# GQA cross-attention with pipelined engines: set-up of constants on the Pool engine, reordered with semaphore waits

A Trainium2 kernel in raw Bass, reviewed for correctness before it was run.

## The reference

~~~python
import numpy as np
import jax
import jax.numpy as jnp
def _softmax(x, axis=-1):
    return jax.nn.softmax(x, axis=axis)
def _gelu(x):
    return jax.nn.gelu(x, approximate=True)
def _silu(x):
    return jax.nn.silu(x)
def _sigmoid(x):
    return jax.nn.sigmoid(x)
def _layernorm(x, axis=-1, eps=1e-05):
    m = jnp.mean(x, axis=axis, keepdims=True)
    v = jnp.var(x, axis=axis, keepdims=True)
    return (x - m) / jnp.sqrt(v + eps)
def _scatter_add(tgt, idx, src, axis=0):
    return tgt.at[idx].add(src)
def _segment_sum(src, seg, n):
    return jax.ops.segment_sum(src, seg, n)
kernel_name = 'mk_xattn_seq_d1_seqx_r4_2ed9c6'
def setup_inputs(seed: int=0):
    np.random.seed(seed)
    _w = jnp.asarray
    def _rec_inputs():
        import jax
        import jax.numpy as jnp
        _rk = jax.random.key(seed)
        x = 7.22e-05 + 1 * jax.random.normal(jax.random.fold_in(_rk, 1), (16, 256, 512), jnp.float32)
        _lenS = 256 - jax.random.randint(jax.random.fold_in(_rk, 7), (16,), 0, max(1, 256 // 4) + 1, jnp.int32)
        _lenS2 = 256 - jax.random.randint(jax.random.fold_in(_rk, 8), (16,), 0, max(1, 256 // 4) + 1, jnp.int32)
        _ctx_2048P = jax.random.normal(jax.random.fold_in(_rk, 11), (16, 16, 512), jnp.float32)
        _ctx_2048c = jax.random.dirichlet(jax.random.fold_in(_rk, 511), 0.3 * jnp.ones((16,), jnp.float32), (16, 256))
        _ctx_2048t = jnp.einsum('bsk,bkd->bsd', _ctx_2048c, _ctx_2048P)
        _ctx_2048t = _ctx_2048t * jax.lax.rsqrt(jnp.mean(jnp.square(_ctx_2048t)) + 1e-12) * 0.953939
        ctx_2048 = 4.13588e-05 + 0.999923 * (_ctx_2048t + 0.3 * jax.random.normal(jax.random.fold_in(_rk, 611), (16, 256, 512), jnp.float32))
        _validS = jnp.arange(256)[None, :] < _lenS[:, None]
        _validS2 = jnp.arange(256)[None, :] < _lenS2[:, None]
        _causal = jnp.tril(jnp.ones((256, 256), dtype=bool))
        mask_Bx1xSxS2_ff0 = jnp.where(jnp.ones((16, 1, 256, 256), dtype=bool), 0.0, -1000000000.0).astype(jnp.float32)
        return (x, ctx_2048, mask_Bx1xSxS2_ff0)
    x, ctx_2048, mask_Bx1xSxS2_ff0 = _rec_inputs()
    def _L0_xattn_setup():
        import jax, jax.numpy as jnp
        import numpy as np
        H = 512
        NH = 32
        KVH = 8
        HD = H // NH
        GROUPS = NH // KVH
        EPS = 1e-06
        B, L, S = (4, 256, 256)
        def _gqa_forward(hidden_state, encoder_hidden_state, encoder_attention_mask, Wq, bq, Wk, bk, Wv, bv, Wo, bo, gamma, beta):
            b, l, _ = hidden_state.shape
            s = encoder_hidden_state.shape[1]
            q = hidden_state @ Wq + bq
            k = encoder_hidden_state @ Wk + bk
            v = encoder_hidden_state @ Wv + bv
            q = q.reshape(b, l, KVH, GROUPS, HD).transpose(0, 2, 3, 1, 4)
            k = k.reshape(b, s, KVH, HD).transpose(0, 2, 1, 3)
            v = v.reshape(b, s, KVH, HD).transpose(0, 2, 1, 3)
            scale = 1.0 / jnp.sqrt(jnp.asarray(HD, q.dtype))
            scores = jnp.einsum('bkgld,bksd->bkgls', q, k) * scale
            scores = scores + encoder_attention_mask[:, :, None, :, :]
            attn = jax.nn.softmax(scores, axis=-1)
            out = jnp.einsum('bkgls,bksd->bkgld', attn, v)
            out = out.transpose(0, 3, 1, 2, 4).reshape(b, l, H)
            out = out @ Wo + bo
            x = out + hidden_state
            mu = jnp.mean(x, axis=-1, keepdims=True)
            var = jnp.var(x, axis=-1, keepdims=True)
            return (x - mu) * jax.lax.rsqrt(var + EPS) * gamma + beta
        key = jax.random.key(seed)
        ks = jax.random.split(key, 12)
        sd = 0.02
        return {'hidden_state': jax.random.normal(ks[0], (B, L, H), jnp.float32), 'encoder_hidden_state': jax.random.normal(ks[1], (B, S, H), jnp.float32), 'encoder_attention_mask': jnp.zeros((B, 1, L, S), jnp.float32), 'Wq': jax.random.normal(ks[2], (H, H), jnp.float32) * sd, 'bq': jnp.zeros((H,), jnp.float32), 'Wk': jax.random.normal(ks[3], (H, KVH * HD), jnp.float32) * sd, 'bk': jnp.zeros((KVH * HD,), jnp.float32), 'Wv': jax.random.normal(ks[4], (H, KVH * HD), jnp.float32) * sd, 'bv': jnp.zeros((KVH * HD,), jnp.float32), 'Wo': jax.random.normal(ks[5], (H, H), jnp.float32) * sd, 'bo': jnp.zeros((H,), jnp.float32), 'gamma': jnp.ones((H,), jnp.float32), 'beta': jnp.zeros((H,), jnp.float32)}
    _L0_xattn_all = _L0_xattn_setup()
    _L0_xattn_in = {k: v for k, v in _L0_xattn_all.items() if k in ('Wq', 'bq', 'Wk', 'bk', 'Wv', 'bv', 'Wo', 'bo', 'gamma', 'beta')}
    del _L0_xattn_all
    return {'x': x, 'ctx_2048': ctx_2048, 'mask_Bx1xSxS2_ff0': mask_Bx1xSxS2_ff0, 'L0_xattn_Wq': _L0_xattn_in['Wq'], 'L0_xattn_bq': _L0_xattn_in['bq'], 'L0_xattn_Wk': _L0_xattn_in['Wk'], 'L0_xattn_bk': _L0_xattn_in['bk'], 'L0_xattn_Wv': _L0_xattn_in['Wv'], 'L0_xattn_bv': _L0_xattn_in['bv'], 'L0_xattn_Wo': _L0_xattn_in['Wo'], 'L0_xattn_bo': _L0_xattn_in['bo'], 'L0_xattn_gamma': _L0_xattn_in['gamma'], 'L0_xattn_beta': _L0_xattn_in['beta']}
def reference(x, ctx_2048, mask_Bx1xSxS2_ff0, L0_xattn_Wq, L0_xattn_bq, L0_xattn_Wk, L0_xattn_bk, L0_xattn_Wv, L0_xattn_bv, L0_xattn_Wo, L0_xattn_bo, L0_xattn_gamma, L0_xattn_beta):
    import jax
    import jax.numpy as jnp
    def _L0_xattn_ref(hidden_state, encoder_hidden_state, encoder_attention_mask, Wq, bq, Wk, bk, Wv, bv, Wo, bo, gamma, beta):
        import jax, jax.numpy as jnp
        import numpy as np
        H = 512
        NH = 32
        KVH = 8
        HD = H // NH
        GROUPS = NH // KVH
        EPS = 1e-06
        B, L, S = (4, 256, 256)
        def _gqa_forward(hidden_state, encoder_hidden_state, encoder_attention_mask, Wq, bq, Wk, bk, Wv, bv, Wo, bo, gamma, beta):
            b, l, _ = hidden_state.shape
            s = encoder_hidden_state.shape[1]
            q = hidden_state @ Wq + bq
            k = encoder_hidden_state @ Wk + bk
            v = encoder_hidden_state @ Wv + bv
            q = q.reshape(b, l, KVH, GROUPS, HD).transpose(0, 2, 3, 1, 4)
            k = k.reshape(b, s, KVH, HD).transpose(0, 2, 1, 3)
            v = v.reshape(b, s, KVH, HD).transpose(0, 2, 1, 3)
            scale = 1.0 / jnp.sqrt(jnp.asarray(HD, q.dtype))
            scores = jnp.einsum('bkgld,bksd->bkgls', q, k) * scale
            scores = scores + encoder_attention_mask[:, :, None, :, :]
            attn = jax.nn.softmax(scores, axis=-1)
            out = jnp.einsum('bkgls,bksd->bkgld', attn, v)
            out = out.transpose(0, 3, 1, 2, 4).reshape(b, l, H)
            out = out @ Wo + bo
            x = out + hidden_state
            mu = jnp.mean(x, axis=-1, keepdims=True)
            var = jnp.var(x, axis=-1, keepdims=True)
            return (x - mu) * jax.lax.rsqrt(var + EPS) * gamma + beta
        return _gqa_forward(hidden_state, encoder_hidden_state, encoder_attention_mask, Wq, bq, Wk, bk, Wv, bv, Wo, bo, gamma, beta)
    x = _L0_xattn_ref(x, ctx_2048, mask_Bx1xSxS2_ff0, L0_xattn_Wq, L0_xattn_bq, L0_xattn_Wk, L0_xattn_bk, L0_xattn_Wv, L0_xattn_bv, L0_xattn_Wo, L0_xattn_bo, L0_xattn_gamma, L0_xattn_beta)
    return x
_drawn_inputs = setup_inputs
def setup_inputs(seed=0):
    import zlib
    import numpy as np
    out = dict(_drawn_inputs(seed))
    spreads = {'L0_xattn_bq': (0.0, 0.8),
     'L0_xattn_bk': (0.0, 0.8),
     'L0_xattn_bv': (0.0, 0.1),
     'L0_xattn_bo': (0.0, 0.1),
     'L0_xattn_gamma': (1.0, 0.2),
     'L0_xattn_beta': (0.0, 0.1)}
    factors = {'L0_xattn_Wq': 7.578, 'L0_xattn_Wk': 7.452}
    for name, (base, spread) in spreads.items():
        noise = np.random.default_rng([zlib.crc32(name.encode()), seed]).standard_normal(out[name].shape)
        drawn = base * np.exp(spread * noise) if base else spread * noise
        out[name] = jnp.asarray(drawn.astype(out[name].dtype))
    for name, factor in factors.items():
        out[name] = (out[name] * factor).astype(out[name].dtype)
    return out
~~~

## The kernel before

This version failed with a data race:

~~~text
RaceCondition: Serialization hazard (Pool instruction with Q7 core 6 writing SBUF partitions 96-111 then Pool instruction with Q7 core 0 writing SBUF partitions 96-111): the earlier instruction is Pool instruction #11 and engine Pool is only synchronized with Pool instructions through #8 when the current instruction issues; two Q7 cores both reading, or both writing, the same 16 SBUF partitions at the same time can corrupt data and hang the Pool engine (seen on trn2 hardware). Make the Pool engine wait for the earlier instruction's completion before it issues the current one.
Earlier instruction:
I-518 :  PL Memset out=[dt.float32@power_set:[[2, 128], [1, 2]]] mode=Const constant=3204448256  update:S[consts]++1
Current instruction:
I-519 :  PL Memset out=[dt.bfloat16@k_stack0_set+196608:[[2048, 3], [1, 2048]]] mode=Const constant=16256  update:S[consts]++1
~~~

~~~python
from contextlib import ExitStack
import concourse.bass as bass
from concourse import mybir
F32 = mybir.dt.float32
F32R = mybir.dt.float32r
BF16 = mybir.dt.bfloat16
I32 = mybir.dt.int32
ALU = mybir.AluOpType
ACT = mybir.ActivationFunctionType
AX = mybir.AxisListType
P = 128
HD = 16
KVH = 8
GROUPS = 4
NH = KVH * GROUPS
EPS = 1e-6
SCALE = 0.25
PAIRS = [(0, 0), (1, 0), (2, 0), (0, 1), (1, 1), (0, 2)]
PARTS = 3
STACK = HD * len(PAIRS)
MROWS = STACK + PARTS
SLOTS = NH
QUADS = 8
GRPS = 4
PV_LAG = 5
AUX = {0: "x2", 1: "x3", 3: "k", 4: "v", 5: "vturn", 6: "q0", 7: "q1", 9: "q2", 10: "q3",
       12: "y0a", 13: "y0b", 15: "y1a", 16: "y1b", 28: "mturn"}
MAX_SLOTS = 26
def max_tiles(s):
    def until(n):
        return min(NH, -(-NH * n // MAX_SLOTS))
    return range(until(s), until(s + 1))
def due(eng, sem, count):
    if not isinstance(count, int) or count > 0:
        eng.wait_ge(sem, count)
def build(nc, x, ctx_in, mask, w_q, b_q, w_k, b_k, w_v, b_v, w_o, b_o, gamma, beta, out):
    NB, L, H = x.shape
    S = ctx_in.shape[1]
    LT, ST = L // P, S // P
    CH = H // P
    assert (LT, ST, CH, L, S) == (2, 2, 4, 256, 256) and NB % 2 == 0 and NB >= 6
    with ExitStack() as stack:
        def sb(name, shape, dt=F32):
            return stack.enter_context(nc.sbuf_tensor(name, shape, dt))
        def sem(name):
            return stack.enter_context(nc.semaphore(name))
        wq = [sb(f"wq_{n}", [P, CH, H], F32R) for n in "hl"]
        wo = [sb(f"wo_{n}", [P, CH, H], F32R) for n in "hl"]
        wk = [sb(f"wk_{n}", [P, CH, P], F32R) for n in "hl"]
        wv = [sb(f"wv_{n}", [P, CH, P], F32R) for n in "hl"]
        bias_q, bias_k, bias_v = sb("bias_q", [P, CH]), sb("bias_k", [P, 1]), sb("bias_v", [P, 1])
        gamma_row, beta_row, bo_row = sb("gamma_row", [P, H]), sb("beta_row", [P, H]), sb("bo_row", [P, H])
        ident, ident16 = sb("ident", [P, P]), sb("ident16", [P, P], BF16)
        ones = sb("ones", [P, 1])
        x_in, c_in = sb("x_in", [P, LT, H]), sb("c_in", [P, ST, H])
        turned = [[sb(f"{a}T_{n}", [P, CH, L], F32R) for n in "hl"] for a in "xc"]
        k_parts = sb("k_parts", [P, PARTS, S], BF16)
        k_rest = sb("k_rest", [P, S])
        q_parts = [sb(f"q_parts{h}", [P, PARTS, 2, L], BF16) for h in range(2)]
        q_rest = sb("q_rest", [P, 2, 2, L])
        v_rows = [sb(f"v_rows{u}", [P, S]) for u in range(2)]
        q_stack = [sb(f"q_stack{u}", [P, NH, L], BF16) for u in range(2)]
        k_stack = [sb(f"k_stack{u}", [P, KVH, S], BF16) for u in range(2)]
        v_ones = [sb(f"v_ones{u}", [P, ST, KVH, 2 * HD]) for u in range(2)]
        neg_max = sb("neg_max", [P, LT, GROUPS, KVH])
        neg_max_rest = sb("neg_max_rest", [P, LT * GROUPS, KVH])
        max_parts = sb("max_parts", [P, LT, GROUPS, PARTS, KVH], BF16)
        max_rows = sb("max_rows", [PARTS * KVH, GROUPS * L], BF16)
        probs = sb("probs", [P, 8, 512])
        sums_t = sb("sums_t", [P, 512])
        recip = sb("recip", [P, 16])
        attn_t = sb("attn_t", [P, 256])
        attn = [sb(f"attn{i}", [P, L]) for i in range(2)]
        attn_parts = [[sb(f"attn_{n}{u}", [P, GRPS, L], F32R) for n in "hl"] for u in range(2)]
        resid = sb("resid", [P, LT, H])
        normed = sb("normed", [P, LT, H])
        stats, mean_var = sb("stats", [P, LT, 6]), sb("mean_var", [P, LT, 2])
        rstd, shift, power = sb("rstd", [P, LT]), sb("shift", [P, LT]), sb("power", [P, LT])
        scan = sb("scan", [P, 4])
        flag = sb("flag", [1, 1], I32)
        mask_in = sb("mask_in", [P, LT, S])
        mask_t = [sb(f"mask_t{u}", [P, ST, L]) for u in range(2)]
        s1_bank = [stack.enter_context(nc.psum_tensor(f"s1_bank{i}", [P, 512], F32)) for i in range(2)]
        s2_bank = [stack.enter_context(nc.psum_tensor(f"s2_bank{i}", [P, 512], F32)) for i in range(2)]
        sum_bank = stack.enter_context(nc.psum_tensor("sum_bank", [P, 512], F32))
        bank = {n: stack.enter_context(nc.psum_tensor(f"bank_{n}", [P, 512], F32)) for n in "abc"}
        turn_bank = {0: bank["a"], 1: bank["b"], 2: bank["c"], 3: bank["a"]}
        q_bank = {0: bank["a"], 1: bank["b"]}
        y_bank = {0: bank["c"], 1: bank["a"]}
        q_scratch = nc.dram_tensor("q_scratch", [2, PARTS * 2, P, L], BF16)
        k_scratch = nc.dram_tensor("k_scratch", [PARTS, P, S], BF16)
        w_in = [sem(f"w_in{i}") for i in range(4)]
        rows_in = sem("rows_in")
        mask_scan_in = sem("mask_scan_in")
        x_loaded, c_loaded, resid_loaded = sem("x_loaded"), sem("c_loaded"), sem("resid_loaded")
        mask_loaded = sem("mask_loaded")
        k_out = sem("k_out")
        q_out = [sem(f"q_out{h}") for h in range(2)]
        stacked = [sem(f"stacked{h}") for h in range(2)]
        max_in = sem("max_in")
        y_out = sem("y_out")
        consts = sem("consts")
        w_high, w_low = sem("w_high"), sem("w_low")
        bias_scaled = sem("bias_scaled")
        scanned, nonzero, flag_sum, flag_set = sem("scanned"), sem("nonzero"), sem("flag_sum"), sem("flag_set")
        turned_pe, proj_pe, vturn_pe = sem("turned_pe"), sem("proj_pe"), sem("vturn_pe")
        s1_ready, mturn_pe, s2_ready = sem("s1_ready"), sem("mturn_pe"), sem("s2_ready")
        pv_done, y_ready = sem("pv_done"), sem("y_ready")
        turned_high, proj_high, v_ready = sem("turned_high"), sem("proj_high"), sem("v_ready")
        max_rows_ready, exp_done, normed_act = sem("max_rows_ready"), sem("exp_done"), sem("normed_act")
        turned_low, rest_done, s1_used, max_split = sem("turned_low"), sem("rest_done"), sem("s1_used"), sem("max_split")
        sums_turned, recip_done, attn_scaled, attn_back = (sem(n) for n in ("sums_turned", "recip_done", "attn_scaled", "attn_back"))
        resid_added, norm_stats = sem("resid_added"), sem("norm_stats")
        s1_masked, s2_masked, mask_turned = sem("s1_masked"), sem("s2_masked"), sem("mask_turned")
        parts_mid, parts_done = sem("parts_mid"), sem("parts_done")
        attn_high, attn_low = sem("attn_high"), sem("attn_low")
        norm_factors = sem("norm_factors")
        resid_biased, gamma_done, out_ready = sem("resid_biased"), sem("gamma_done"), sem("out_ready")
        block = stack.enter_context(nc.Block())
        STEPS_BEFORE = range(-2, 1)
        LOOP_START, LOOP_END = 1, NB - 4
        STEPS_AFTER = range(NB - 3, NB + 1)
        def stages(t):
            if not isinstance(t, int):
                return True, True, True, True
            return 0 <= t + 2 < NB, 0 <= t + 1 < NB, 0 <= t < NB, 0 <= t - 1 < NB
        stage_wq = probs[:, 0:CH, :]
        stage_wo = probs[:, CH:2 * CH, :]
        stage_wk = resid[:, 0, :].rearrange("p (c n) -> p c n", c=CH)
        stage_wv = resid[:, 1, :].rearrange("p (c n) -> p c n", c=CH)
        scan_cols = NB * L * S // P // 2
        scan_part = [q_stack[i][:, :, :].rearrange("p h l -> p (h l)").bitcast(F32)[:, 0:scan_cols] for i in range(2)]
        @block.sync
        def _(sp):
            def rows(ap):
                return ap.rearrange("(t p) d -> p t d", p=P)
            def stack_half(b_parity, half):
                for j, (qp, kp) in enumerate(PAIRS):
                    sp.dma_start(q_stack[b_parity][HD * j:HD * (j + 1), 16 * half:16 * (half + 1), :],
                                 q_scratch[half, 2 * qp:2 * qp + 2].rearrange("m (h d) l -> d (m h) l", d=HD)).then_inc(stacked[half], 16)
                    sp.dma_start(k_stack[b_parity][HD * j:HD * (j + 1), 4 * half:4 * (half + 1), :],
                                 k_scratch[kp, 64 * half:64 * (half + 1)].rearrange("(h d) l -> d h l", d=HD)).then_inc(stacked[half], 16)
            def step(t, par, general):
                project, maxima, attend, output = stages(t)
                if maxima and general is not None:
                    with sp.If(general != 0):
                        due(sp, mask_turned, t + 1)
                        sp.dma_start(mask_in[:, :, :], rows(mask[t + 1, 0])).then_inc(mask_loaded, 16)
                if maxima:
                    due(sp, s2_ready, SLOTS * t)
                    sp.wait_ge(q_out[1], 16 * (t + 2))
                    sp.wait_ge(k_out, 16 * (t + 2))
                    stack_half(1 - par, 1)
                if output:
                    sp.wait_ge(w_low, 4)
                    due(sp, normed_act, 2 * (t - 1))
                    sp.dma_start(resid[:, :, :], rows(x[t - 1])).then_inc(resid_loaded, 16)
                if project:
                    b2 = t + 2
                    if not isinstance(t, int) or t + 3 < NB:
                        sp.wait_ge(turned_pe, 4 * b2 + 2)
                        sp.dma_start(x_in[:, :, :], rows(x[t + 3])).then_inc(x_loaded, 16)
                        sp.wait_ge(turned_pe, 4 * b2 + 4)
                        sp.dma_start(c_in[:, :, :], rows(ctx_in[t + 3])).then_inc(c_loaded, 16)
                    sp.wait_ge(parts_done, 3 * b2 + 1)
                    for h in range(2):
                        due(sp, stacked[h], 192 * b2)
                    sp.dma_start(k_scratch.rearrange("m p l -> p m l"), k_parts[:, :, :]).then_inc(k_out, 16)
                    sp.wait_ge(parts_done, 3 * b2 + 2)
                    sp.dma_start(q_scratch[0].rearrange("m p l -> p m l"),
                                 q_parts[0][:, :, :, :].rearrange("p a m l -> p (a m) l")).then_inc(q_out[0], 16)
                    sp.wait_ge(parts_done, 3 * b2 + 3)
                    sp.dma_start(q_scratch[1].rearrange("m p l -> p m l"),
                                 q_parts[1][:, :, :, :].rearrange("p a m l -> p (a m) l")).then_inc(q_out[1], 16)
                    sp.wait_ge(k_out, 16 * (b2 + 1))
                    sp.wait_ge(q_out[0], 16 * (b2 + 1))
                    due(sp, s2_ready, SLOTS * t + SLOTS // 2)
                    if isinstance(t, int) and t < 0:
                        sp.wait_ge(scanned, t + 3)
                    stack_half(par, 0)
                if output:
                    sp.wait_ge(out_ready, 2 * t)
                    sp.dma_start(rows(out[t - 1]), normed[:, :, :]).then_inc(y_out, 16)
                if maxima:
                    sp.wait_ge(max_rows_ready, t + 2)
                    for part in range(PARTS):
                        sp.dma_start(q_stack[1 - par][STACK + part:STACK + part + 1, :, :].rearrange("o (k g) l -> o k (g l)", k=KVH),
                                     max_rows[part * KVH:(part + 1) * KVH, :]).then_inc(max_in, 16)
            sp.dma_start(x_in[:, :, :], rows(x[0])).then_inc(x_loaded, 16)
            sp.dma_start(c_in[:, :, :], rows(ctx_in[0])).then_inc(c_loaded, 16)
            for w, staged, s in ((w_k, stage_wk, w_in[1]), (w_v, stage_wv, w_in[2]), (w_q, stage_wq, w_in[0])):
                sp.dma_start(staged, w.rearrange("(c p) n -> p c n", p=P)).then_inc(s, 16)
            with nc.allow_non_contiguous_dma("biases, once"):
                sp.dma_start(bias_q[:, :], b_q.rearrange("(m p) -> p m", p=P)).then_inc(rows_in, 16)
                sp.dma_start(bias_k[:, :], b_k.rearrange("(p o) -> p o", o=1)).then_inc(rows_in, 16)
                sp.dma_start(bias_v[:, :], b_v.rearrange("(p o) -> p o", o=1)).then_inc(rows_in, 16)
            whole = mask.rearrange("b o l s -> (b o l s)").rearrange("(i p n) -> i p n", i=2, p=P)
            for i in range(2):
                sp.dma_start(scan_part[i], whole[i]).then_inc(mask_scan_in, 16)
            sp.dma_start(stage_wo, w_o.rearrange("(c p) n -> p c n", p=P)).then_inc(w_in[3], 16)
            for row, src in ((gamma_row, gamma), (beta_row, beta), (bo_row, b_o)):
                sp.dma_start(row[:, :], src.partition_broadcast(P)).then_inc(rows_in, 16)
            step(-2, 0, None)
            sp.wait_ge(flag_set, 1)
            general = sp.value_load(flag[0:1, 0:1], min_val=0, max_val=1)
            for t in STEPS_BEFORE[1:]:
                step(t, t % 2, general)
            with sp.Fori(LOOP_START, LOOP_END, 2) as t:
                step(t, 1, general)
                step(t + 1, 0, general)
            for t in STEPS_AFTER:
                step(t, t % 2, general)
            sp.wait_ge(y_out, 16 * NB)
        @block.gpsimd
        def _(pool):
            for i, m in enumerate((ident, ident16)):
                nc.gpsimd.memset(m[:, :], 0.0).then_inc(consts, 1)
                pool.wait_ge(consts, 2 * i + 1)
                nc.gpsimd.affine_select(out=m[:, :], in_=m[:, :], compare_op=ALU.not_equal, fill=1.0, base=0,
                                        pattern=[[-1, P]], channel_multiplier=1).then_inc(consts, 1)
            nc.gpsimd.memset(ones[:, :], 1.0).then_inc(consts, 1)
            nc.gpsimd.memset(power[:, :], -0.5).then_inc(consts, 1)
            for u in range(2):
                nc.gpsimd.memset(k_stack[u][STACK:MROWS, :, :], 1.0).then_inc(consts, 1)
                nc.gpsimd.memset(v_ones[u][:, :, :, HD:2 * HD], 1.0).then_inc(consts, 1)
            def split_parts(b2, n, first, parts, rest):
                pool.wait_ge(rest_done, 3 * b2 + n + 1)
                due(pool, k_out if n == 0 else q_out[n - 1], 16 * b2)
                nc.gpsimd.tensor_copy(parts(1), rest).then_inc(parts_mid, 1)
                pool.wait_ge(parts_mid, 3 * b2 + n + 1)
                nc.gpsimd.tensor_tensor(parts(2), rest, parts(1), ALU.subtract).then_inc(parts_done, 1)
            def split_attn(b, par, grp):
                pool.wait_ge(attn_back, 4 * b + grp + 1)
                if grp == 0:
                    due(pool, y_ready, 2 * (b - 1))
                high, low = (attn_parts[par][i][:, grp, :] for i in range(2))
                nc.gpsimd.tensor_copy(high, attn[grp % 2][:, :]).then_inc(attn_high, 1)
                pool.wait_ge(attn_high, 4 * b + grp + 1)
                nc.gpsimd.tensor_tensor(low, attn[grp % 2][:, :], high.bitcast(F32), ALU.subtract).then_inc(attn_low, 1)
            def norm_scale(b):
                pool.wait_ge(norm_stats, 4 * b + 4)
                nc.gpsimd.tensor_scalar(rstd[:, :], mean_var[:, :, 1], EPS, None, ALU.add).then_inc(norm_factors, 1)
                pool.wait_ge(norm_factors, 4 * b + 1)
                nc.gpsimd.tensor_tensor(rstd[:, :], rstd[:, :], power[:, :], ALU.pow).then_inc(norm_factors, 1)
                pool.wait_ge(norm_factors, 4 * b + 2)
                nc.gpsimd.tensor_tensor(shift[:, :], mean_var[:, :, 0], rstd[:, :], ALU.mult).then_inc(norm_factors, 1)
                pool.wait_ge(norm_factors, 4 * b + 3)
                nc.gpsimd.tensor_scalar(shift[:, :], shift[:, :], -1.0, None, ALU.mult).then_inc(norm_factors, 1)
            def gamma_beta(b, lt):
                pool.wait_ge(normed_act, 2 * b + lt + 1)
                nc.gpsimd.tensor_tensor(normed[:, lt, :], normed[:, lt, :], gamma_row[:, :], ALU.mult).then_inc(gamma_done, 1)
                pool.wait_ge(gamma_done, 2 * b + lt + 1)
                nc.gpsimd.tensor_tensor(normed[:, lt, :], normed[:, lt, :], beta_row[:, :], ALU.add).then_inc(out_ready, 1)
            def step(t, par):
                project, maxima, attend, output = stages(t)
                if output:
                    split_attn(t - 1, 1 - par, 3)
                    pool.wait_ge(rows_in, 96)
                    pool.wait_ge(resid_loaded, 16 * t)
                    nc.gpsimd.tensor_tensor(resid[:, :, :], resid[:, :, :], bo_row[:, :].unsqueeze(1).broadcast_to([P, LT, H]),
                                            ALU.add).then_inc(resid_biased, 1)
                if project:
                    split_parts(t + 2, 0, True, lambda i: k_parts[:, i, :], k_rest[:, :])
                    split_parts(t + 2, 1, False, lambda i: q_parts[0][:, i, :, :], q_rest[:, 0, :, :])
                if attend:
                    split_attn(t, par, 0)
                if project:
                    split_parts(t + 2, 2, False, lambda i: q_parts[1][:, i, :, :], q_rest[:, 1, :, :])
                if output:
                    norm_scale(t - 1)
                    gamma_beta(t - 1, 0)
                if attend:
                    split_attn(t, par, 1)
                if output:
                    gamma_beta(t - 1, 1)
                if attend:
                    split_attn(t, par, 2)
            for t in STEPS_BEFORE:
                step(t, t % 2)
            with pool.Fori(LOOP_START, LOOP_END, 2) as t:
                step(t, 1)
                step(t + 1, 0)
            for t in STEPS_AFTER:
                step(t, t % 2)
        @block.tensor
        def _(pe):
            def turn(t, i):
                b2, src = t + 2, (x_in, c_in)[i // 2]
                if i == 0:
                    pe.wait_ge(x_loaded, 16 * (b2 + 1))
                    due(pe, resid_added, 2 * (t - 1))
                    due(pe, rest_done, 3 * b2)
                if i == 1:
                    due(pe, max_rows_ready, t + 1)
                if i == 2:
                    pe.wait_ge(c_loaded, 16 * (b2 + 1))
                    due(pe, v_ready, t + 1)
                if i == 3:
                    pe.wait_ge(turned_low, 4 * b2 + 1)
                for c in range(2):
                    for lt in range(LT):
                        f = 2 * (i % 2) + c
                        last = nc.tensor.transpose(turn_bank[i][:, c * L + lt * P:c * L + (lt + 1) * P],
                                                   src[:, lt, f * P:(f + 1) * P], ident[:, :])
                last.then_inc(turned_pe, 1)
            def project_rows(dst, w, cols, src, inc=None):
                for c in range(CH):
                    for a, b in ((0, 0), (0, 1), (1, 0)):
                        last = nc.tensor.matmul(dst, w[a][:, c, cols], src[b][:, c, :],
                                                start=(c == 0 and (a, b) == (0, 0)), stop=(c == CH - 1 and a == 1))
                if inc is not None:
                    last.then_inc(inc, 1)
            def y_half(b, par, lt, part):
                if part == 0:
                    pe.wait_ge(attn_low, 4 * (b + 1))
                    if lt == 0:
                        pe.wait_ge(w_low, 4)
                for c in range(2 * part, 2 * part + 2):
                    for m, n in ((0, 0), (0, 1), (1, 0)):
                        last = nc.tensor.matmul(y_bank[lt][:, :], attn_parts[par][m][:, c, lt * P:(lt + 1) * P], wo[n][:, c, :],
                                                start=(c == 0 and (m, n) == (0, 0)), stop=(c == CH - 1 and m == 1))
                if part == 1:
                    last.then_inc(y_ready, 1)
            def scores_for_max(b, par, head):
                if head % 16 == 0:
                    pe.wait_ge(stacked[head // 16], 192 * (b + 1))
                if not isinstance(b, int) or b > 0 or head >= 2:
                    pe.wait_ge(s1_used, NH * b + head - 1)
                for lt in range(LT):
                    last = nc.tensor.matmul(s1_bank[head % 2][:, lt * S:(lt + 1) * S],
                                            q_stack[par][0:STACK, head, lt * P:(lt + 1) * P],
                                            k_stack[par][0:STACK, head // GROUPS, :], start=True, stop=True)
                last.then_inc(s1_ready, 1)
            def scores(b, par, j):
                grp, st, kv, pair = j // 8, j // 4 % 2, j // 2 % 2, j % 2
                kvh = 2 * grp + kv
                head = kvh * GROUPS + 2 * pair
                if j == 0:
                    pe.wait_ge(max_in, 48 * (b + 1))
                if not isinstance(b, int) or b > 0 or j >= 2:
                    pe.wait_ge(exp_done, SLOTS * b + j - 1)
                nc.tensor.matmul(s2_bank[j % 2][:, :], k_stack[par][0:MROWS, kvh, st * P:(st + 1) * P],
                                 q_stack[par][0:MROWS, head:head + 2, :], start=True, stop=True).then_inc(s2_ready, 1)
            def weighted_sums(b, par, q):
                grp, st = q // 2, q % 2
                pe.wait_ge(exp_done, SLOTS * b + 4 * q + 4)
                if q == 0:
                    pe.wait_ge(v_ready, b + 1)
                if st == 0:
                    due(pe, sums_turned, 4 * b + grp)
                for c in range(4):
                    last = nc.tensor.matmul(sum_bank[32 * c:32 * (c + 1), :], v_ones[par][:, st, 2 * grp + c // 2, :],
                                            probs[:, 4 * (q % 2) + c, :], start=(st == 0), stop=(st == 1))
                last.then_inc(pv_done, 1)
            def aux(t, par, what):
                project, maxima, attend, output = stages(t)
                b2 = t + 2
                if what in ("x2", "x3") and project:
                    turn(t, int(what[1]))
                if what == "k" and project:
                    pe.wait_ge(turned_low, 4 * b2 + 4)
                    project_rows(bank["b"][:, 0:S], wk, slice(0, P), turned[1])
                if what == "v" and project:
                    project_rows(bank["b"][:, S:2 * S], wv, slice(0, P), turned[1], proj_pe)
                if what == "vturn" and maxima:
                    if project:
                        pe.wait_ge(turned_low, 4 * b2 + 3)
                    else:
                        pe.wait_ge(resid_added, 2 * (t - 1))
                    pe.wait_ge(proj_high, 3 * (t + 1) + 1)
                    for st in range(ST):
                        last = nc.tensor.transpose(bank["c"][:, st * P:(st + 1) * P],
                                                   v_rows[1 - par][:, st * P:(st + 1) * P], ident[:, :])
                    last.then_inc(vturn_pe, 1)
                if what in ("q0", "q1", "q2", "q3") and project:
                    m = int(what[1])
                    if m == 2:
                        pe.wait_ge(rest_done, 3 * b2 + 1)
                    project_rows(q_bank[m // 2][:, m % 2 * L:(m % 2 + 1) * L], wq, slice(m * P, (m + 1) * P), turned[0],
                                 proj_pe if m % 2 else None)
                if what[0] == "y" and output:
                    lt, part = int(what[1]), "ab".index(what[2])
                    if part == 0 and lt == 0:
                        if maxima:
                            pe.wait_ge(v_ready, t + 2)
                        elif not isinstance(t, int) or t > 1:
                            pe.wait_ge(resid_added, 2 * (t - 1))
                    if part == 0 and lt == 1:
                        if project:
                            pe.wait_ge(rest_done, 3 * b2 + 2)
                        else:
                            pe.wait_ge(resid_added, 2 * (t - 1))
                    y_half(t - 1, 1 - par, lt, part)
                if what == "mturn" and maxima:
                    if project:
                        pe.wait_ge(rest_done, 3 * b2 + 3)
                    else:
                        pe.wait_ge(max_rows_ready, t + 1)
                    pe.wait_ge(max_split, 4 * (t + 2))
                    rows = bank["b"][:, :].bitcast(BF16)
                    for g in range(GROUPS):
                        for lt in range(LT):
                            last = nc.tensor.transpose(rows[0:PARTS * KVH, g * L + lt * P:g * L + (lt + 1) * P],
                                                       max_parts[:, lt, g, :, :].rearrange("p a k -> p (a k)"), ident16[:, :])
                    last.then_inc(mturn_pe, 1)
            def step(t, par):
                project, maxima, attend, output = stages(t)
                if project:
                    turn(t, 0)
                    turn(t, 1)
                if output:
                    weighted_sums(t - 1, 1 - par, QUADS - 1)
                for s in range(SLOTS):
                    if attend:
                        scores(t, par, s)
                    if maxima:
                        for head in max_tiles(s):
                            scores_for_max(t + 1, 1 - par, head)
                    if attend and s >= PV_LAG and (s - PV_LAG) % 4 == 0:
                        weighted_sums(t, par, (s - PV_LAG) // 4)
                    if s in AUX:
                        if isinstance(t, int) and t == -2 and AUX[s] in ("k", "v", "q0"):
                            pe.wait_ge(w_low, {"k": 1, "v": 2, "q0": 3}[AUX[s]])
                        aux(t, par, AUX[s])
            pe.wait_ge(consts, 10)
            step(-2, 0)
            pe.wait_ge(nonzero, 1)
            nc.tensor.matmul(s1_bank[0][0:1, 0:1], scan[:, 3:4], ones[:, :], start=True, stop=True).then_inc(flag_sum, 1)
            pe.wait_ge(flag_set, 1)
            for t in STEPS_BEFORE[1:]:
                step(t, t % 2)
            with pe.Fori(LOOP_START, LOOP_END, 2) as t:
                step(t, 1)
                step(t + 1, 0)
            for t in STEPS_AFTER:
                step(t, t % 2)
        @block.scalar
        def _(act):
            def turned_to_parts(t, i):
                act.wait_ge(turned_pe, 4 * (t + 2) + i + 1)
                if i == 0:
                    due(act, proj_pe, 3 * (t + 2))
                nc.scalar.activation(turned[i // 2][0][:, 2 * (i % 2):2 * (i % 2) + 2, :],
                                     turn_bank[i][:, :].rearrange("p (c l) -> p c l", c=2), ACT.Copy).then_inc(turned_high, 1)
            def step(t, par, general):
                project, maxima, attend, output = stages(t)
                b2 = t + 2
                if project:
                    turned_to_parts(t, 0)
                    turned_to_parts(t, 1)
                for s in range(SLOTS):
                    if attend:
                        act.wait_ge(s2_masked if general else s2_ready, SLOTS * t + s + 1)
                        if s % 4 == 0:
                            due(act, pv_done, QUADS * t + s // 4 - 1)
                        nc.scalar.activation(probs[:, s % 8, :], s2_bank[s % 2][:, :], ACT.Exp).then_inc(exp_done, 1)
                    what = AUX.get(s)
                    if what in ("x2", "x3") and project:
                        turned_to_parts(t, int(what[1]))
                    if what == "v" and project:
                        act.wait_ge(proj_pe, 3 * b2 + 1)
                        due(act, k_out, 16 * b2)
                        nc.scalar.activation(k_parts[:, 0, :], bank["b"][:, 0:S], ACT.Identity, bias=bias_k[:, 0:1])
                        due(act, vturn_pe, b2 - 1)
                        nc.scalar.activation(v_rows[par][:, :], bank["b"][:, S:2 * S], ACT.Identity,
                                             bias=bias_v[:, 0:1]).then_inc(proj_high, 1)
                    if what == "vturn" and maxima:
                        act.wait_ge(vturn_pe, t + 2)
                        due(act, pv_done, QUADS * t)
                        nc.scalar.activation(v_ones[1 - par][:, :, :, 0:HD],
                                             bank["c"][:, 0:S].rearrange("p (s k d) -> p s k d", s=ST, k=KVH),
                                             ACT.Copy).then_inc(v_ready, 1)
                    if what in ("q1", "q3") and project:
                        half = int(what[1]) // 2
                        act.wait_ge(proj_pe, 3 * b2 + 2 + half)
                        due(act, q_out[half], 16 * b2)
                        for m in range(2):
                            last = nc.scalar.activation(q_parts[half][:, 0, m, :], q_bank[half][:, m * L:(m + 1) * L],
                                                        ACT.Identity, bias=bias_q[:, 2 * half + m:2 * half + m + 1])
                        last.then_inc(proj_high, 1)
                    if s in NORM_SLOTS and output:
                        lt = NORM_SLOTS.index(s)
                        act.wait_ge(norm_factors, 4 * t)
                        if lt == 0:
                            due(act, y_out, 16 * (t - 1))
                        nc.scalar.activation(normed[:, lt, :], resid[:, lt, :], ACT.Identity, bias=shift[:, lt:lt + 1],
                                             scale=rstd[:, lt:lt + 1]).then_inc(normed_act, 1)
                    if what == "mturn" and maxima:
                        act.wait_ge(mturn_pe, t + 2)
                        due(act, max_in, 48 * (t + 1))
                        nc.scalar.activation(max_rows[:, :], bank["b"][:, :].bitcast(BF16)[0:PARTS * KVH, :],
                                             ACT.Copy).then_inc(max_rows_ready, 1)
            act.wait_ge(rows_in, 48)
            nc.scalar.activation(bias_q[:, :], bias_q[:, :], ACT.Copy, scale=SCALE).then_inc(bias_scaled, 1)
            for i, (staged, w, scale) in enumerate(((stage_wk, wk, 1.0), (stage_wv, wv, 1.0), (stage_wq, wq, SCALE), (stage_wo, wo, 1.0))):
                if i < 3:
                    act.wait_ge(w_in[(1, 2, 0)[i]], 16)
                    nc.scalar.activation(w[0][:, :, :], staged, ACT.Copy, scale=scale).then_inc(w_high, 1)
            act.wait_ge(bias_scaled, 1)
            step(-2, 0, False)
            act.wait_ge(w_in[3], 16)
            nc.scalar.activation(wo[0][:, :, :], stage_wo, ACT.Copy).then_inc(w_high, 1)
            act.wait_ge(w_low, 4)
            act.wait_ge(flag_set, 1)
            flagged = act.value_load(flag[0:1, 0:1], min_val=0, max_val=1)
            def steps(general):
                for t in STEPS_BEFORE[1:]:
                    step(t, t % 2, general)
                with act.Fori(LOOP_START, LOOP_END, 2) as t:
                    step(t, 1, general)
                    step(t + 1, 0, general)
                for t in STEPS_AFTER:
                    step(t, t % 2, general)
            with act.If(flagged != 0):
                steps(True)
            with act.Else():
                steps(False)
        @block.vector
        def _(dve):
            def turned_to_parts(t, i):
                n = 4 * (t + 2) + i + 1
                dve.wait_ge(turned_high, n)
                cols = slice(2 * (i % 2), 2 * (i % 2) + 2)
                high, low = turned[i // 2]
                nc.vector.tensor_tensor(low[:, cols, :], turn_bank[i][:, :].rearrange("p (c l) -> p c l", c=2),
                                        high[:, cols, :].bitcast(F32), ALU.subtract).then_inc(turned_low, 1)
            def take_max(b, par, head, general):
                tile = s1_bank[head % 2][:, :].rearrange("p (t s) -> p t s", t=LT)
                dve.wait_ge(s1_ready, NH * b + head + 1)
                if general:
                    if head == 0:
                        dve.wait_ge(mask_loaded, 16 * (b + 1))
                    nc.vector.tensor_tensor(tile, tile, mask_in[:, :, :], ALU.add).then_inc(s1_masked, 1)
                    dve.wait_ge(s1_masked, NH * b + head + 1)
                nc.vector.tensor_reduce(neg_max[:, :, head % GROUPS, head // GROUPS], tile, AX.X, ALU.max,
                                        negate=True).then_inc(s1_used, 1)
            def add_mask(b, par, j):
                st = j // 4 % 2
                tile = s2_bank[j % 2][:, :].rearrange("p (h l) -> p h l", h=2)
                dve.wait_ge(s2_ready, SLOTS * b + j + 1)
                nc.vector.tensor_tensor(tile, tile, mask_t[par][:, st, :].unsqueeze(1).broadcast_to([P, 2, L]),
                                        ALU.add).then_inc(s2_masked, 1)
            def turn_mask(b, par):
                for i in range(L // 32):
                    lt, r = i // 4, 32 * (i % 4)
                    for q in range(4):
                        src = mask_in[r:r + 32, lt, :].rearrange("p (t q s) -> p t q s", t=ST, q=4)[:, :, q, :]
                        last = nc.vector.transpose(mask_t[par][32 * q:32 * (q + 1), :, 32 * i:32 * (i + 1)], src)
                last.then_inc(mask_turned, 1)
            def rest_of(b2, n):
                dve.wait_ge(proj_high, 3 * b2 + n + 1)
                if n == 0:
                    due(dve, parts_done, 3 * b2)
                    nc.vector.scalar_tensor_tensor(k_rest[:, :], bank["b"][:, 0:S], bias_k[:, 0:1], k_parts[:, 0, :],
                                                   ALU.add, ALU.subtract).then_inc(rest_done, 1)
                else:
                    for m in range(2):
                        last = nc.vector.scalar_tensor_tensor(
                            q_rest[:, n - 1, m, :], q_bank[n - 1][:, m * L:(m + 1) * L], bias_q[:, 2 * (n - 1) + m:2 * (n - 1) + m + 1],
                            q_parts[n - 1][:, 0, m, :], ALU.add, ALU.subtract)
                    last.then_inc(rest_done, 1)
            def split_max(b, i):
                nm = neg_max[:, :, :, :].rearrange("p t g k -> p (t g) k")
                part = [max_parts[:, :, :, a, :].rearrange("p t g k -> p (t g) k") for a in range(PARTS)]
                if i == 0:
                    dve.wait_ge(s1_used, NH * (b + 1))
                    due(dve, mturn_pe, b)
                    op = nc.vector.tensor_copy(part[0], nm)
                else:
                    dve.wait_ge(max_split, 4 * b + i)
                if i == 1:
                    op = nc.vector.tensor_tensor(neg_max_rest[:, :, :], nm, part[0], ALU.subtract)
                if i == 2:
                    op = nc.vector.tensor_copy(part[1], neg_max_rest[:, :, :])
                if i == 3:
                    op = nc.vector.tensor_tensor(part[2], neg_max_rest[:, :, :], part[1], ALU.subtract)
                op.then_inc(max_split, 1)
            def finish_sums(b, grp, i):
                n = 4 * b + grp + 1
                if i == 0:
                    dve.wait_ge(pv_done, QUADS * b + 2 * grp + 2)
                    nc.vector.transpose(sums_t[:, :], sum_bank[:, :]).then_inc(sums_turned, 1)
                if i == 1:
                    dve.wait_ge(sums_turned, n)
                    nc.vector.reciprocal(recip[:, :], sums_t[:, :].rearrange("p (n r) -> p n r", r=32)[:, :, HD]).then_inc(recip_done, 1)
                if i == 2:
                    dve.wait_ge(recip_done, n)
                    nc.vector.tensor_tensor(attn_t[:, :].rearrange("p (n g d) -> p g n d", g=2, d=HD),
                                            sums_t[:, :].rearrange("p (g n r) -> p g n r", g=2, r=32)[:, :, :, 0:HD],
                                            recip[:, :].rearrange("p (g n) -> p g n", g=2).unsqueeze(3).broadcast_to([P, 2, 8, HD]),
                                            ALU.mult).then_inc(attn_scaled, 1)
                if i == 3:
                    dve.wait_ge(attn_scaled, n)
                    due(dve, attn_low, n - 2)
                    nc.vector.transpose(attn[grp % 2][:, :], attn_t[:, :]).then_inc(attn_back, 1)
            def norm(b, lt, i):
                n = 4 * b + 2 * lt
                if i == 0:
                    dve.wait_ge(y_ready, 2 * b + lt + 1)
                    if lt == 0:
                        dve.wait_ge(resid_biased, b + 1)
                    nc.vector.tensor_tensor(resid[:, lt, :], y_bank[lt][:, :], resid[:, lt, :], ALU.add).then_inc(resid_added, 1)
                if i == 1:
                    dve.wait_ge(resid_added, 2 * b + lt + 1)
                    nc.vector.bn_stats(stats[:, lt, :], resid[:, lt, :]).then_inc(norm_stats, 1)
                if i == 2:
                    dve.wait_ge(norm_stats, n + 1)
                    nc.vector.bn_aggr(mean_var[:, lt, :], stats[:, lt, :]).then_inc(norm_stats, 1)
            def step(t, par, general):
                project, maxima, attend, output = stages(t)
                if project:
                    turned_to_parts(t, 0)
                    turned_to_parts(t, 1)
                for s in range(SLOTS):
                    if general and attend:
                        add_mask(t, par, s)
                    tiles = list(max_tiles(s)) if maxima else []
                    for k in range(2):
                        if k < len(tiles):
                            take_max(t + 1, 1 - par, tiles[k], general)
                        i = 2 * s + k
                        if output and i < 4:
                            finish_sums(t - 1, 3, i)
                        for grp in range(3):
                            if attend and 0 <= i - 2 * (PV_LAG + 4 + 1 + 8 * grp) < 4:
                                finish_sums(t, grp, i - 2 * (PV_LAG + 5 + 8 * grp))
                        if output:
                            for lt in range(LT):
                                if 0 <= i - 2 * Y_SLOTS[lt] < 3:
                                    norm(t - 1, lt, i - 2 * Y_SLOTS[lt])
                        if maxima and 0 <= i - 2 * MAX_SLOTS < 4:
                            split_max(t + 1, i - 2 * MAX_SLOTS)
                    what = AUX.get(s)
                    if what in ("x2", "x3") and project:
                        turned_to_parts(t, int(what[1]))
                    if project and what in ("v", "q1", "q3"):
                        rest_of(t + 2, ("v", "q1", "q3").index(what))
                if general and maxima:
                    turn_mask(t + 1, 1 - par)
            for i, (staged, w, scale) in enumerate(((stage_wk, wk, 1.0), (stage_wv, wv, 1.0), (stage_wq, wq, SCALE))):
                dve.wait_ge(w_high, i + 1)
                nc.vector.scalar_tensor_tensor(w[1][:, :, :], staged, scale, w[0][:, :, :].bitcast(F32), ALU.mult, ALU.subtract).then_inc(w_low, 1)
            dve.wait_ge(bias_scaled, 1)
            step(-2, 0, False)
            dve.wait_ge(mask_scan_in, 32)
            for i in range(2):
                nc.vector.tensor_reduce(scan[:, i:i + 1], scan_part[i], AX.X, ALU.max, apply_absolute_value=True).then_inc(scanned, 1)
            dve.wait_ge(scanned, 2)
            nc.vector.tensor_tensor(scan[:, 2:3], scan[:, 0:1], scan[:, 1:2], ALU.max).then_inc(scanned, 1)
            dve.wait_ge(scanned, 3)
            nc.vector.tensor_scalar(scan[:, 3:4], scan[:, 2:3], 0.0, None, ALU.not_equal).then_inc(nonzero, 1)
            dve.wait_ge(flag_sum, 1)
            nc.vector.tensor_scalar(flag[:, :], s1_bank[0][0:1, 0:1], 0.0, None, ALU.is_gt).then_inc(flag_set, 1)
            dve.wait_ge(w_high, 4)
            nc.vector.scalar_tensor_tensor(wo[1][:, :, :], stage_wo, 1.0, wo[0][:, :, :].bitcast(F32), ALU.mult, ALU.subtract).then_inc(w_low, 1)
            dve.wait_ge(flag_set, 1)
            flagged = dve.value_load(flag[0:1, 0:1], min_val=0, max_val=1)
            def steps(general):
                for t in STEPS_BEFORE[1:]:
                    step(t, t % 2, general)
                with dve.Fori(LOOP_START, LOOP_END, 2) as t:
                    step(t, 1, general)
                    step(t + 1, 0, general)
                for t in STEPS_AFTER:
                    step(t, t % 2, general)
            with dve.If(flagged != 0):
                steps(True)
            with dve.Else():
                steps(False)
Y_SLOTS = (14, 17)
NORM_SLOTS = (21, 22)
_INS = ["x", "ctx_2048", "mask_Bx1xSxS2_ff0", "L0_xattn_Wq", "L0_xattn_bq", "L0_xattn_Wk", "L0_xattn_bk", "L0_xattn_Wv",
        "L0_xattn_bv", "L0_xattn_Wo", "L0_xattn_bo", "L0_xattn_gamma", "L0_xattn_beta"]
def kernel(**inputs):
    import numpy as np
    import concourse.bacc as bacc
    from concourse.bass_utils import run_bass_kernel_spmd
    nc = bacc.Bacc("TRN2", target_bir_lowering=False, num_devices=1)
    arrays, args = {}, []
    for name in _INS:
        a = np.ascontiguousarray(inputs[name])
        arrays[f"in_{name}"] = a
        args.append(nc.dram_tensor(f"in_{name}", a.shape, mybir.dt.from_np(a.dtype), kind="ExternalInput").ap())
    out = nc.dram_tensor("out_y", inputs["x"].shape, F32, kind="ExternalOutput").ap()
    build(nc, *args, out)
    r = run_bass_kernel_spmd(nc, [arrays], core_ids=[0])
    return r.results[0]["out_y"]
~~~

## The change

The kernel runs sixteen batches of grouped-query cross-attention plus layer norm as a software pipeline over all five engines, with hand-placed semaphores. The change reorders the constant fills on the Pool engine: the full-height `v_ones` fills come first, then the three-row fills of `k_stack` at partitions 96 to 98. Each three-row fill waits for every earlier Pool fill, and a last wait keeps later Pool work behind them. This is meant to keep two Q7 cores from writing the same sixteen partitions at once.

~~~diff
--- before.py
+++ after.py
@@ -220,10 +220,13 @@
                                         pattern=[[-1, P]], channel_multiplier=1).then_inc(consts, 1)
             nc.gpsimd.memset(ones[:, :], 1.0).then_inc(consts, 1)
             nc.gpsimd.memset(power[:, :], -0.5).then_inc(consts, 1)
             for u in range(2):
+                nc.gpsimd.memset(v_ones[u][:, :, :, HD:2 * HD], 1.0).then_inc(consts, 1)
+            for u in range(2):
+                pool.wait_ge(consts, 8 + u)
                 nc.gpsimd.memset(k_stack[u][STACK:MROWS, :, :], 1.0).then_inc(consts, 1)
-                nc.gpsimd.memset(v_ones[u][:, :, :, HD:2 * HD], 1.0).then_inc(consts, 1)
+            pool.wait_ge(consts, 10)
             def split_parts(b2, n, first, parts, rest):
                 pool.wait_ge(rest_done, 3 * b2 + n + 1)
                 due(pool, k_out if n == 0 else q_out[n - 1], 16 * b2)
                 nc.gpsimd.tensor_copy(parts(1), rest).then_inc(parts_mid, 1)
~~~

## The check

The check is the build for the chip, then a run in the instruction-level simulator with its race detector on. The run must end, and the outputs must be finite and agree with the reference within bounds. The ways it can end:

A. it passes
B. a data race: two accesses to the same memory (SBUF, PSUM or DRAM) that nothing orders, a PSUM bank conflict among them
C. a semaphore race: a wait that different increments can meet, or an increment or clear that is not ordered with a wait and can change what the wait sees
D. deadlock or hang: instructions wait on each other for ever, whether the build finds the cycle, the simulator stops, or the run times out
E. NaN or inf turns up in an output or on the way
F. wrong values: finite, but they differ from the reference by more than the check allows
G. a read of memory that was never written or still holds another tile's data, or an access out of bounds
H. the build refuses the kernel: no space, an operand or instruction that the hardware rules do not allow, or a check of the builder such as low-precision accumulation
I. the chip stops the program with an error

## The review, before the run

**Changed code.** `consts` counts 1 to 4 over the two identities, 5 for `ones`, 6 for `power`, and 7 and 8 for `v_ones`. `pool.wait_ge(consts, 8 + u)` asks for 8 and then 9, and the last wait asks for 10. At each wait the number equals every increment issued so far, so only full completion meets it. The reported pair, `power` against `k_stack[0]`, is now ordered. All later Pool operations cover 128 partitions, so each core stays on its own sixteen. PE still waits for 10, the unchanged total.

**Banks, checked safe.**
- Bank a goes turn 0, turn 3, q0/q1, y1. It is guarded by `turned_low`, `rest_done` and `resid_added`.
- Bank b goes turn 1, k/v, q2/q3, mturn. It is guarded by `turned_low`, `rest_done` and `max_rows_ready`.
- Bank c goes turn 2, vturn, y0. It is guarded by `turned_low`, `v_ready` and `resid_added`.
- `s1_bank` and `s2_bank` alternate, and counts `NH * b + head - 1` and `SLOTS * b + j - 1` free the right half.
- `sum_bank` waits for `4 * b + grp` turns, and its four column groups lie in separate quadrants.

**SBUF reuse, checked safe.**
- A `probs` quad waits for `QUADS * t + s // 4 - 1`, which means quad q-2 is done.
- `attn` waits for `n - 2`, and `attn_parts` for `y_ready` at `2 * (b - 1)`.
- `resid` reloads only after `normed_act`, and `normed` is rewritten only after `y_out`.
- `q_stack` is overwritten after `s2_ready` at 32t or 32t+16, and first after `scanned`.
- `stage_wo` in `probs` is released by `w_low` at 4.

**Trips.** The steps run -2 to 0, then 1 to 12 in pairs, then 13 to 16. Loads reach `x[15]`. At t=1 the symbolic waits come to zero and none is negative. No cycle turned up: DVE and ACT work of a slot follows the PE work it needs.

**DMA counts.** `stacked` at 192, `max_in` at 48, `mask_scan_in` at 32, `k_out`, each `q_out`, `x_loaded` and `c_loaded` all wait for the total issued so far. The next transfers on these semaphores are issued only after such a wait. The four weight loads have a semaphore each.

**Least trusted place.** `rows_in` breaks that pattern. Six SP transfers add 16 each: `bias_q`, `bias_k`, `bias_v`, then `gamma_row`, `beta_row`, `bo_row`. SP issues all six without waiting for anything in between. ACT runs `act.wait_ge(rows_in, 48)` and then scales `bias_q`.

The value 48 is only half of 96. A mixture of partial completions, some of them from the three row loads, can supply it while a bias is still landing. The Trainium skill's page "DMA: Bandwidth & Descriptors" says completion is not FIFO per issuing engine, and warns about transfers in flight that share one semaphore.

No other semaphore holds the row loads back until ACT has passed this wait. The later reads of `bias_k` and `bias_v` by ACT and DVE rest on the same wait. Only Pool's `wait_ge(rows_in, 96)` is sound.

The earlier run stopped among the first Pool fills, probably before the queued bias loads could meet this wait, so that run does not clear it. If the detector treats SP transfers as ordered in their queue, the wait is accepted and nothing else found would fail. A second semaphore for the three row loads would remove the doubt.

**Values.** The split bf16 pairs, the negated-maximum rows against rows of ones, the block-transpose layout `32c + 16g + d`, and the scaling of both `wq` and `bias_q` agree with the reference. The zero mask takes the plain path. No unwritten read was found: rows 99 and up of `q_stack` are read only by the scan, after their load. The previous version reached simulation, so space and operand rules held.

Chances: A 40, B 7, C 45, D 3, E 1, F 2, G 1, H 1, I 0.

Forecast: C

## The result

The version failed with a semaphore race.

~~~text
SemaphoreRace: Activation (I-3277) waits for semaphore $104 rows_in >= 48, which can be met by SP (I-57) (incremented it to 16), SP (I-58) (incremented it to 32), SP (I-59) (incremented it to 48) and also by SP (I-63) (incremented it to 64), SP (I-64) (incremented it to 80), SP (I-65) (incremented it to 96): on hardware the wait may pass after either.
~~~

## The repair

A later version passed the same check. Against the failing version:

~~~diff
--- before.py
+++ after.py
@@ -90,7 +90,7 @@
         q_scratch = nc.dram_tensor("q_scratch", [2, PARTS * 2, P, L], BF16)
         k_scratch = nc.dram_tensor("k_scratch", [PARTS, P, S], BF16)
         w_in = [sem(f"w_in{i}") for i in range(4)]
-        rows_in = sem("rows_in")
+        biases_in, rows_in = sem("biases_in"), sem("rows_in")
         mask_scan_in = sem("mask_scan_in")
         x_loaded, c_loaded, resid_loaded = sem("x_loaded"), sem("c_loaded"), sem("resid_loaded")
         mask_loaded = sem("mask_loaded")
@@ -191,9 +191,9 @@
             for w, staged, s in ((w_k, stage_wk, w_in[1]), (w_v, stage_wv, w_in[2]), (w_q, stage_wq, w_in[0])):
                 sp.dma_start(staged, w.rearrange("(c p) n -> p c n", p=P)).then_inc(s, 16)
             with nc.allow_non_contiguous_dma("biases, once"):
-                sp.dma_start(bias_q[:, :], b_q.rearrange("(m p) -> p m", p=P)).then_inc(rows_in, 16)
-                sp.dma_start(bias_k[:, :], b_k.rearrange("(p o) -> p o", o=1)).then_inc(rows_in, 16)
-                sp.dma_start(bias_v[:, :], b_v.rearrange("(p o) -> p o", o=1)).then_inc(rows_in, 16)
+                sp.dma_start(bias_q[:, :], b_q.rearrange("(m p) -> p m", p=P)).then_inc(biases_in, 16)
+                sp.dma_start(bias_k[:, :], b_k.rearrange("(p o) -> p o", o=1)).then_inc(biases_in, 16)
+                sp.dma_start(bias_v[:, :], b_v.rearrange("(p o) -> p o", o=1)).then_inc(biases_in, 16)
             whole = mask.rearrange("b o l s -> (b o l s)").rearrange("(i p n) -> i p n", i=2, p=P)
             for i in range(2):
                 sp.dma_start(scan_part[i], whole[i]).then_inc(mask_scan_in, 16)
@@ -258,7 +258,7 @@
                 project, maxima, attend, output = stages(t)
                 if output:
                     split_attn(t - 1, 1 - par, 3)
-                    pool.wait_ge(rows_in, 96)
+                    pool.wait_ge(rows_in, 48)
                     pool.wait_ge(resid_loaded, 16 * t)
                     nc.gpsimd.tensor_tensor(resid[:, :, :], resid[:, :, :], bo_row[:, :].unsqueeze(1).broadcast_to([P, LT, H]),
                                             ALU.add).then_inc(resid_biased, 1)
@@ -493,7 +493,7 @@
                         due(act, max_in, 48 * (t + 1))
                         nc.scalar.activation(max_rows[:, :], bank["b"][:, :].bitcast(BF16)[0:PARTS * KVH, :],
                                              ACT.Copy).then_inc(max_rows_ready, 1)
-            act.wait_ge(rows_in, 48)
+            act.wait_ge(biases_in, 48)
             nc.scalar.activation(bias_q[:, :], bias_q[:, :], ACT.Copy, scale=SCALE).then_inc(bias_scaled, 1)
             for i, (staged, w, scale) in enumerate(((stage_wk, wk, 1.0), (stage_wv, wv, 1.0), (stage_wq, wq, SCALE), (stage_wo, wo, 1.0))):
                 if i < 3:
~~~

## Which parts matter

Each of these was run through the same check:

- only the part of the repair at lines 93 to 93 (from `rows_in = sem("rows_in")`) of the failing version: failed with a semaphore race, as before
- only the part of the repair at lines 261 to 261 (from `pool.wait_ge(rows_in, 96)`) of the failing version: failed with a semaphore race, as before
- the repair without its part at lines 194 to 196 (from `sp.dma_start(bias_q[:, :], b_q.rearrange("(m p) -> p m", p=P)).then_in`) of the failing version: deadlocked ("DeadlockException: Deadlock detected! / simulate(): machine quiescent with 26 timeline(s) still parked — deadlock: /   core 0 I-3277: parked on SemWait { wait: SyncWait { sync_type: semaphore, id: 104, ant_name: Some("biases_in"), wait_mode: sem_ge_imm, wait_value: Some(48), wait_reg: None }, receive_overhead_ns: 8 }")
- the repair without its part at lines 261 to 261 (from `pool.wait_ge(rows_in, 96)`) of the failing version: deadlocked ("DeadlockException: Deadlock detected! / simulate(): machine quiescent with 12 timeline(s) still parked — deadlock: /   core 0 I-1906: parked on DeviceAcquire { device: Engine { engine: PE, component: WAIT_STAGE }, role: OTHER, parts: DeviceParts { mask: 65535, mode: 0 } }")
- the repair without its part at lines 496 to 496 (from `act.wait_ge(rows_in, 48)`) of the failing version: passed the check

## Why

**The fault.** One semaphore, `rows_in`, counts six SP transfers of 16 each. The loads of `bias_q`, `bias_k` and `bias_v` come first. Two mask loads and the `w_o` load follow on other semaphores. Then the loop over `(gamma_row, gamma), (beta_row, beta), (bo_row, b_o)` adds three more. SP waits for nothing between the first of the six and the last.

ACT's first instruction is `act.wait_ge(rows_in, 48)`, after which it scales `bias_q` in place. The wait is meant for the three biases, but the total is 6 × 16 = 96. The value 48 can be made up of different sets of completions.

The message lists exactly this. I-57, I-58 and I-59 take the count to 16, 32 and 48, and I-63, I-64 and I-65 take it to 64, 80 and 96. The gap from I-60 to I-62 fits the two mask loads and the `w_o` load. Nothing makes SP hold the last three until ACT has passed its wait, so different increments can meet it.

These lines were already in the kernel before the change. The earlier run stopped at the Pool fills I-518 and I-519 and did not report them. The changed Pool lines have nothing to do with this fault. The repair keeps them and passes, so the check accepts the new Pool order. Whether each of its three waits is needed was not run.

**The repair, part by part.**

- The declaration of `biases_in` does nothing alone: that run failed as before.
- The `then_inc(biases_in, 16)` lines remove the mixture. `rows_in` then totals 48 and `biases_in` totals 48, so a wait for 48 on either is a wait for everything on it. Without these lines nothing raises `biases_in`. ACT, which waits at its first instruction, is then parked there for good, as the tool line for I-3277 says.
- `pool.wait_ge(rows_in, 48)` follows from the new total. Alone it leaves the race. When it is left out, the holder comes first in code order: SP's three row loads, before `step(-2, 0, None)`, give 48 and nothing raises `rows_in` later. The waiter, Pool's `wait_ge(rows_in, 96)`, is first reached in the loop step t = 1, and cannot be met. The printed PE line (I-1906) is taken to be a consequence; it does not name Pool.
- `act.wait_ge(biases_in, 48)` is not needed for the check to pass. Without it ACT waits for `rows_in >= 48`, now the three row loads only, and reads biases whose own semaphore nobody waits for.

That last run separates two things. Here the semaphore complaint went away once the wait equalled the total of its semaphore, although the wait names the wrong transfers. Why the bias reads then raised no data race is not shown. It fits a detector that takes a later SP transfer's completion to cover earlier ones, but no run tests that.

The whole repair is a cure and does more than silence the check: ACT waits for the full count of the three bias loads whose data it reads next. The evidence does not settle whether the variant without the ACT line is sound on hardware.

## On a chip

It could do harm. The Trainium skill's page "DMA: Bandwidth & Descriptors" says a transfer finishes on up to 16 engines independently, and that transfers in flight on one semaphore can fill a count early, seen on trn2 as stale partitions. By the code, a late piece of `bias_q` could then miss the scaling by `SCALE`; engines that are ahead would have to finish the mask and `w_o` loads queued between first, so it may be rare, and no chip run is shown.

## The review in hindsight

The review was right and named the line. The step that decided it was setting the wait against the total: "The value 48 is only half of 96", together with the remark that SP issues all six transfers without a wait in between. It also judged that the earlier run had probably stopped too soon to clear this place.

One hedge was weaker than it looked: "If the detector treats SP transfers as ordered in their queue, the wait is accepted". It joins the order of the data to the ambiguity of the count. The run without the repaired ACT line passes with the bias loads waited for only through later SP transfers, while the mixed count was refused. So the two questions appear to be judged apart, and the 40 given to A may have rested partly on joining them. The cure it proposed, a second semaphore to part the two groups of loads, is the repair's idea with the new name on the other group.

## What to carry to other kernels

For each DMA semaphore, add up every increment that can be issued before a given wait is passed, and compare the sum with the wait. If it is larger and the later ones are not held back behind the counted ones, raise the wait to the sum, part the transfers onto separate semaphores or hold the later ones back. When increments move to another semaphore, recount every wait on both, because a stale total such as 96 against 48 deadlocks. A passing check does not show that a wait names the transfers whose data is read next.
